# Reordering of the first-layernorm statistics, graph loads and key-row writes across the sync, vector and GpSimd schedules of a two-layer graph network

A Trainium2 kernel in raw Bass, reviewed for correctness before it was run.

## The reference

~~~python
import numpy as np
import jax
import jax.numpy as jnp
def _softmax(x, axis=-1):
    return jax.nn.softmax(x, axis=axis)
def _gelu(x):
    return jax.nn.gelu(x, approximate=True)
def _silu(x):
    return jax.nn.silu(x)
def _sigmoid(x):
    return jax.nn.sigmoid(x)
def _layernorm(x, axis=-1, eps=1e-5):
    m = jnp.mean(x, axis=axis, keepdims=True)
    v = jnp.var(x, axis=axis, keepdims=True)
    return (x - m) / jnp.sqrt(v + eps)
def _scatter_add(tgt, idx, src, axis=0):
    return tgt.at[idx].add(src)
def _segment_sum(src, seg, n):
    return jax.ops.segment_sum(src, seg, n)
kernel_name = 'mk_adj_preln_d2_adj_256_6af9d3'
def setup_inputs(seed: int = 0):
    np.random.seed(seed)
    _w = jnp.asarray
    def _rec_inputs():
        import jax
        import jax.numpy as jnp
        _gk = jax.random.key(seed)
        x = -0.0002928 + 1 * jax.random.normal(jax.random.fold_in(_gk, 1), (128, 128, 256), jnp.float32)
        _a = jax.random.bernoulli(jax.random.fold_in(_gk, 2), 0.03125, (128, 128, 128))
        _a = jnp.logical_or(_a, jnp.swapaxes(_a, -1, -2))
        _a = jnp.logical_or(_a, jnp.eye(128, dtype=bool))
        _af = _a.astype(jnp.float32)
        _af = _af * jax.random.uniform(jax.random.fold_in(_gk, 3), (128, 128, 128), jnp.float32, 0.05, 1)
        adj = _af
        return x, adj
    x, adj = _rec_inputs()
    def _L0_gnn_setup():
        import jax, jax.numpy as jnp
        import numpy as np
        key = jax.random.key(seed)
        k1, k2, k3, k4 = jax.random.split(key, 4)
        B, N, F_in, F_out = (8, 2048, 256, 256)
        x = jax.random.normal(k1, (B, N, F_in), dtype=jnp.float32)
        adj = jax.random.uniform(k2, (B, N, N), dtype=jnp.float32)
        stdv = 1.0 / np.sqrt(F_out)
        weight = jax.random.uniform(k3, (F_in, F_out), dtype=jnp.float32, minval=-stdv, maxval=stdv)
        bias = jax.random.uniform(k4, (F_out,), dtype=jnp.float32, minval=-stdv, maxval=stdv)
        return {'x': x, 'adj': adj, 'weight': weight, 'bias': bias}
    _L0_gnn_all = _L0_gnn_setup()
    _L0_gnn_in = {k: v for k, v in _L0_gnn_all.items() if k in ('weight', 'bias', )}
    del _L0_gnn_all
    def _L1_gnn_setup():
        import jax, jax.numpy as jnp
        import numpy as np
        DIM = 256
        HEADS = 8
        BS = 8
        N = 1024
        NEG = -1000000000.0
        key = jax.random.key(seed)
        ks = jax.random.split(key, 8)
        feats = jax.random.normal(ks[0], (BS, N, DIM), dtype=jnp.float32)
        adj_mat = (jax.random.uniform(ks[1], (BS, N, N)) < 0.1).astype(jnp.float32)
        s = 1.0 / np.sqrt(DIM)
        fc_w = jax.random.normal(ks[2], (DIM, DIM * HEADS), dtype=jnp.float32) * s
        fc_b = jnp.zeros((DIM * HEADS,), dtype=jnp.float32)
        q_w = jax.random.normal(ks[3], (DIM, 1), dtype=jnp.float32) * s
        q_b = jnp.zeros((1,), dtype=jnp.float32)
        k_w = jax.random.normal(ks[4], (DIM, 1), dtype=jnp.float32) * s
        k_b = jnp.zeros((1,), dtype=jnp.float32)
        fp_w = jax.random.normal(ks[5], (DIM * HEADS, DIM), dtype=jnp.float32) * (1.0 / np.sqrt(DIM * HEADS))
        fp_b = jnp.zeros((DIM,), dtype=jnp.float32)
        return {'feats': feats, 'adj_mat': adj_mat, 'fc_w': fc_w, 'fc_b': fc_b, 'q_w': q_w, 'q_b': q_b, 'k_w': k_w, 'k_b': k_b, 'fp_w': fp_w, 'fp_b': fp_b}
    _L1_gnn_all = _L1_gnn_setup()
    _L1_gnn_in = {k: v for k, v in _L1_gnn_all.items() if k in ('fc_w', 'fc_b', 'q_w', 'q_b', 'k_w', 'k_b', 'fp_w', 'fp_b', )}
    del _L1_gnn_all
    return {
        "x": x,
        "adj": adj,
        "L0_gnn_weight": _L0_gnn_in["weight"],
        "L0_gnn_bias": _L0_gnn_in["bias"],
        "L1_gnn_fc_w": _L1_gnn_in["fc_w"],
        "L1_gnn_fc_b": _L1_gnn_in["fc_b"],
        "L1_gnn_q_w": _L1_gnn_in["q_w"],
        "L1_gnn_q_b": _L1_gnn_in["q_b"],
        "L1_gnn_k_w": _L1_gnn_in["k_w"],
        "L1_gnn_k_b": _L1_gnn_in["k_b"],
        "L1_gnn_fp_w": _L1_gnn_in["fp_w"],
        "L1_gnn_fp_b": _L1_gnn_in["fp_b"],
    }
def reference(x, adj, L0_gnn_weight, L0_gnn_bias, L1_gnn_fc_w, L1_gnn_fc_b, L1_gnn_q_w, L1_gnn_q_b, L1_gnn_k_w, L1_gnn_k_b, L1_gnn_fp_w, L1_gnn_fp_b):
    import jax
    import jax.numpy as jnp
    def _L0_gnn_ref(x, adj, weight, bias):
        import jax, jax.numpy as jnp
        import numpy as np
        support = jnp.einsum('bni,io->bno', x, weight)
        out = jnp.einsum('bnm,bmo->bno', adj, support)
        return out + bias
    def _L1_gnn_ref(feats, adj_mat, fc_w, fc_b, q_w, q_b, k_w, k_b, fp_w, fp_b):
        import jax, jax.numpy as jnp
        import numpy as np
        DIM = 256
        HEADS = 8
        BS = 8
        N = 1024
        NEG = -1000000000.0
        bs, n, dim = feats.shape
        feat_proj = (feats @ fc_w + fc_b).reshape(bs, n, HEADS, dim).transpose(0, 2, 1, 3)
        q = feat_proj @ q_w + q_b
        k = feat_proj @ k_w + k_b
        logits = q + jnp.swapaxes(k, -1, -2)
        masked = logits + (1.0 - adj_mat[:, None]) * NEG
        masked = jax.nn.leaky_relu(masked, negative_slope=0.01)
        attn = jax.nn.softmax(masked, axis=-1)
        out = attn @ feat_proj
        out = out.transpose(0, 2, 1, 3).reshape(bs, n, HEADS * dim)
        out = out @ fp_w + fp_b + feats
        return jax.nn.sigmoid(out)
    h = jnp.maximum(_layernorm(x, axis=-1), 0.0)
    x = x + _L0_gnn_ref(h, adj, L0_gnn_weight, L0_gnn_bias)
    h = jnp.maximum(_layernorm(x, axis=-1), 0.0)
    x = x + _L1_gnn_ref(h, adj, L1_gnn_fc_w, L1_gnn_fc_b, L1_gnn_q_w, L1_gnn_q_b, L1_gnn_k_w, L1_gnn_k_b, L1_gnn_fp_w, L1_gnn_fp_b)
    return x
_drawn_inputs = setup_inputs
def setup_inputs(seed=0):
    import zlib
    import numpy as np
    out = dict(_drawn_inputs(seed))
    spreads = {'L1_gnn_fc_b': (0.0, 0.661), 'L1_gnn_fp_b': (0.0, 0.646)}
    factors = {'L0_gnn_bias': 2.747}
    for name, (base, spread) in spreads.items():
        noise = np.random.default_rng([zlib.crc32(name.encode()), seed]).standard_normal(out[name].shape)
        drawn = base * np.exp(spread * noise) if base else spread * noise
        out[name] = jnp.asarray(drawn.astype(out[name].dtype))
    for name, factor in factors.items():
        out[name] = (out[name] * factor).astype(out[name].dtype)
    return out
~~~

## The kernel before

This version passed the check below.

Parts that the change does not touch are left out, as marked.

~~~python
from contextlib import ExitStack
import concourse.bass as bass
from concourse import mybir
F32 = mybir.dt.float32
F32R = mybir.dt.float32r
ALU = mybir.AluOpType
ACT = mybir.ActivationFunctionType
P = 128
D = 256
DT = D // P
H = 8
J = 2
NEG = 1.0e9
SLOPE = 0.01
EPS = 1e-5
BANK = 512
HC = 4
NC = H // HC
CH = HC * P
KEYS = J * H
ROWS = 2 * H
KQ = 32
WIDE = D + ROWS
PITCH = D + 64
LINE = 64
SPAN = 256
U = 3
RSIZE = 4
WARM = 10
PIECES = ((0, 1), (1, 2), (2, 3), (3, 4), (4, 6), (6, 8))
STARTS = [h for h, _ in PIECES]
A0, A1, A2, B0, B1, B2, SIXTH = range(7)
HERE, THERE = 7, 8
PARTS = 9
LAST = (HERE, THERE)
TERMS = 6
RING = ((B0, -1), (A1, 0), (A2, 0), (THERE, 1), (A0, 0), (B1, 0), (SIXTH, 0), (B2, 0))
TRING = ((3, -1), (0, 0), (1, 0), (2, 0))
BEFORE = ((A0, A1), (A2, SIXTH, HERE)), ((B0, B1), (B2, SIXTH, THERE))
def gnn_pair(nc, graph, identity, head_mask, row_coef, w0, bias0, fc_wT, fc_b, qk_w, q_b, k_b, fp_w, fp_b, out):
    NP = graph.shape[0]
# ... lines 42 to 46 left out
    with ExitStack() as ctx:
        def sb(name, shape, dt=F32, align=32):
            return ctx.enter_context(nc.sbuf_tensor(name, shape, dt, align_bytes=align))
        def psum(name, shape):
            return ctx.enter_context(nc.psum_tensor(name, shape, F32))
        def sem(name):
            return ctx.enter_context(nc.semaphore(name))
# ... lines 54 to 95 left out
        key_rows = [nc.dram_tensor(f"key_rows{k}", [J * H, P], F32).ap() for k in range(U)]
# ... lines 97 to 177 left out
        def _(sp):
# ... lines 179 to 196 left out
            def load_output_bias():
                sp.dma_start(c_row[:], fp_b.partition_broadcast(P)).then_inc(s_crow, 16)
            def load(p, q):
                if has(p - U):
                    sp.wait_ge(a_h0f, 2 * (p - U + 1))
                    sp.wait_ge(pe_ah, p - U + 1)
                    sp.wait_ge(g_xb, p - U + 1)
                    sp.wait_ge(g_t, p - U + 1)
                if has(p - 1):
                    sp.wait_ge(s_loaded, 16 * (p + 1) - 16)
                sp.dma_start(g_in[q][:], graph[p]).then_inc(s_loaded, 16)
            def store(p):
                sp.wait_ge(g_res, p + 1)
                sp.dma_start(out[p].rearrange("n (j d) -> n j d", j=J), res).then_inc(s_stored, 16)
            def keys_out(p, q):
                sp.wait_ge(v_rows, p + 1)
                sp.dma_start(key_rows[q], rows[:]).then_inc(s_rows, 16)
            def keys_in(p, q, j):
                sp.wait_ge(s_rows, 16 * (p + 1))
                if has(p - 1):
                    sp.wait_ge(s_keys[j], 16 * p)
                if not has(p - 1):
                    sp.wait_ge(v_m, H * DT)
                if isinstance(p, int) and p == U - 1:
                    sp.wait_ge(v_cpart, H)
                sp.dma_start(keys[q][:, j, :, :].rearrange("p h n -> p (h n)"),
                             key_rows[q][j * H:(j + 1) * H, :].rearrange("r n -> (r n)").partition_broadcast(P))\
                  .then_inc(s_keys[j], 16)
            def store_graph(p, j):
                sp.wait_ge(g_res, p + 1 + j)
                sp.dma_start(out[p][:, j * D:(j + 1) * D], res[:, j, :]).then_inc(s_stored, 16)
            def begin():
                load(0, 0)
                weights_in(0)
                weights_out(0)
                load_w0()
                weights_out(1)
                weights_in(1)
                weights_out(2)
                weights_in(2)
                load(1, 1)
                weights_in(3)
                load_bias0()
                weights_out(3)
                weights_out(4)
                weights_in(4)
                load(2, 2)
                weights_out(5)
                weights_in(5)
                load_query_bias()
                load_key_bias()
                load(3, 0)
                load_identity()
                load(4, 1)
                load_output_bias()
                keys_out(0, 0)
                keys_in(0, 0, 0)
                keys_in(0, 0, 1)
                keys_out(1, 1)
                load(5, 2)
                keys_in(1, 1, 0)
                keys_in(1, 1, 1)
                keys_out(2, 2)
                keys_in(2, 2, 0)
                keys_in(2, 2, 1)
                load(6, 0)
                load(7, 1)
                store(0)
                keys_out(3, 0)
                keys_in(3, 0, 0)
                keys_in(3, 0, 1)
                store(1)
                keys_out(4, 1)
                keys_in(4, 1, 0)
                keys_in(4, 1, 1)
                load(8, 2)
                store(2)
                keys_out(5, 2)
            def step(i, q):
                load(i + 3, q)
                keys_in(i - 1, (q + 2) % U, 0)
                keys_in(i - 1, (q + 2) % U, 1)
                store(i - 3)
                keys_out(i, q)
            def finish():
                load(63, 0)
                keys_in(59, 2, 0)
                keys_in(59, 2, 1)
                store(57)
                keys_out(60, 0)
                keys_in(60, 0, 0)
                keys_in(60, 0, 1)
                store(58)
                keys_out(61, 1)
                keys_in(61, 1, 0)
                keys_in(61, 1, 1)
                store(59)
                keys_out(62, 2)
                keys_in(62, 2, 0)
                keys_in(62, 2, 1)
                store(60)
                keys_out(63, 0)
                keys_in(63, 0, 0)
                keys_in(63, 0, 1)
                store(61)
                store(62)
                store_graph(63, 0)
                store_graph(63, 1)
            begin()
            steady(sp, step, 6, 60)
            finish()
            sp.wait_ge(s_stored, 16 * (NP + 1))
        @block.tensor
        def _(pe):
            def split(out_ap, pairs, first=True, last=True, part=slice(None)):
                terms = [(w, m) for (wh, wl), (mh, ml) in pairs for w, m in ((wl, mh), (wh, ml), (wh, mh))]
                for n, (w, m) in list(enumerate(terms))[part]:
                    mm = pe.matmul(out_ap, w, m, start=first and n == 0, stop=last and n == len(terms) - 1)
                return mm
            def warm():
                pe.wait_ge(g_ones, 1)
                for n in range(WARM):
                    pe.matmul(tbank[:, 0:P], ones[:], ones[:], start=True, stop=True)
            def fold(n):
                h, dt = n // DT, n % DT
                if dt == 0 and h in STARTS:
                    pe.wait_ge(s_weights[STARTS.index(h)], 32)
                if n == 0:
                    pe.wait_ge(g_qk, 2)
                if n >= RSIZE:
                    pe.wait_ge(v_m, n - RSIZE + 1)
                for kt in range(DT):
                    t = h * DT + kt
                    mm = pe.matmul(gbank[n % RSIZE][:, 0:D + 2], fcT_sb[t // H][:, t % H, dt * P:(dt + 1) * P],
                                   fp_sb[t // H][:, t % H, :], start=kt == 0, stop=kt == DT - 1)
                mm.then_inc(pe_m, 1)
            def key_query_bias():
                pe.wait_ge(v_bias, 4)
                pe.matmul(ybank[:, 0:ROWS], ones[:], b_rows[:], start=True, stop=True).then_inc(pe_bias, 1)
            def output_bias():
                pe.wait_ge(v_kqbias, 1)
                pe.wait_ge(v_cpart, H * DT)
                pe.matmul(ybank[:, 0:D], ones[:], c_part, start=True, stop=True).then_inc(pe_crow, 1)
            def ring_free(n, p):
                bank, m, pair = tenant(RING, RSIZE, n, p)
                if has(pair):
                    pe.wait_ge(v_g[m], pair + 1)
                return gbank[bank]
            def aggregate(p, q):
                pe.wait_ge(a_h0f, 2 * (p + 1))
                if has(p - 1):
                    pe.wait_ge(v_x1, p)
                for j in range(J):
                    for dt in range(DT):
                        mm = pe.matmul(sums[:, j, dt, :], h0_f[q][:, j, dt * P:(dt + 1) * P], adjT_of(q)[:, j, :],
                                       start=True, stop=True)
                mm.then_inc(pe_ah, 1)
            def turn_keys(p, q):
                for j in range(J):
                    pe.wait_ge(v_kq[j], p + 1)
                pe.wait_ge(v_g[HERE], p + 1)
                pe.transpose(turned, kq_sb[q][:, 0, :, :].rearrange("p j h -> p (j h)"), ident[:]).then_inc(pe_turn, 1)
            def transform(p, q):
                pe.wait_ge(v_ah, p + 1)
                if not has(p - 1):
                    pe.wait_ge(v_w0lo, 1)
# ... lines 363 to 658 left out
        def _(dve):
# ... lines 660 to 699 left out
            def output_row():
                dve.wait_ge(pe_crow, 1)
                dve.wait_ge(s_crow, 16)
                dve.tensor_tensor(c_row[:], c_row[:], ybank[:, 0:D], ALU.add).then_inc(v_crow, 1)
            def stats0(p, q):
                dve.wait_ge(s_loaded, 16 * (p + 1))
                for j in range(J):
                    dve.bn_stats(st0[q][:, j, :], x_of(q)[:, j, :]).then_inc(v_st0, 1)
            def mean0(p, q):
                dve.wait_ge(v_st0, 2 * (p + 1))
                dve.memset(gate[:, q:q + 1], 0.0)
# ... lines 711 to 734 left out
            def keys_queries(p, q, j):
# ... lines 736 to 738 left out
                dve.tensor_tensor(kq_sb[q][:, :, j, :], last_bank(j, p)[:, D:WIDE].rearrange("p (k h) -> p k h", k=2),
                                  kq_bias[:].rearrange("p (k h) -> p k h", k=2), ALU.add).then_inc(v_kq[j], 1)
            def key_rows_out(p):
                dve.wait_ge(pe_turn, p + 1)
                if has(p - 1):
# ... lines 744 to 789 left out
            def begin():
                stats0(0, 0)
                bias_rows()
                mean0(0, 0)
                bias_part(0)
                bias_part(1)
# ... lines 796 to 807 left out
                fold_low(5)
                stats0(1, 1)
                residual0(0, 0)
                mean0(1, 1)
                stats1(0, 0)
                bias_part(7)
# ... lines 814 to 817 left out
                bias_part(9)
                stats0(2, 2)
                fold_low(8)
                fold_low(9)
                fold_low(10)
                mean0(2, 2)
                bias_part(10)
                fold_low(11)
                key_query_bias()
                stats0(3, 0)
                fold_low(12)
                fold_low(13)
                ah_rest(1, 1)
                mean0(3, 0)
                fold_low(14)
                fold_low(15)
# ... lines 834 to 839 left out
                last_low(0, 0, 1)
                key_rows_out(0)
                bias_part(11)
                mean1(1, 1)
                ah_rest(2, 2)
                bias_part(12)
                stats0(4, 1)
                bias_part(13)
                residual0(2, 2)
                mean0(4, 1)
                stats1(2, 2)
                bias_part(14)
# ... lines 852 to 859 left out
                last_low(1, 1, 1)
                key_rows_out(1)
                g_low(0, A0)
                mask_min(0, 0, 0, 0)
# ... lines 864 to 897 left out
                inverse(1, 0, 1)
                key_rows_out(2)
                leaky(1, 1, 0)
                pT_low(1, 0, 0)
# ... lines 902 to 904 left out
                mask_min(1, 1, 1, 1)
                stats0(5, 2)
                leaky(1, 1, 1)
                pT_low(1, 0, 1)
                g_low(1, SIXTH)
                g_low(1, B1)
                inverse(1, 1, 1)
                residual0(3, 0)
                stats1(3, 0)
                mean1(3, 0)
                g_low(1, B0)
                g_low(1, B2)
                pT_low(1, 1, 0)
                mask_min(2, 2, 0, 1)
                mask_min(2, 2, 0, 0)
                leaky(2, 0, 0)
                hT_low(3, 0)
                pT_low(1, 1, 1)
                leaky(2, 0, 1)
                mask_min(2, 2, 1, 0)
                mask_min(2, 2, 1, 1)
                inverse(2, 0, 0)
                keys_queries(3, 0, 0)
                keys_queries(3, 0, 1)
                last_low(3, 0, 0)
                g_low(2, A1)
                ah_rest(4, 1)
                leaky(2, 1, 1)
                inverse(2, 0, 1)
                add_feats(1, 1)
                key_rows_out(3)
                leaky(2, 1, 0)
                g_low(2, A2)
                last_low(3, 0, 1)
                pT_low(2, 0, 0)
                g_low(2, A0)
                mean0(5, 2)
                residual0(4, 1)
                inverse(2, 1, 0)
                stats1(4, 1)
                inverse(2, 1, 1)
                stats0(6, 0)
                mean1(4, 1)
                mean0(6, 0)
                pT_low(2, 0, 1)
                g_low(2, SIXTH)
                g_low(2, B1)
                g_low(2, B0)
                g_low(2, B2)
                pT_low(2, 1, 0)
                mask_min(3, 0, 0, 0)
                leaky(3, 0, 0)
                hT_low(4, 1)
                g_low(3, A1)
                mask_min(3, 0, 0, 1)
                pT_low(2, 1, 1)
                g_low(3, A2)
                inverse(3, 0, 0)
                leaky(3, 0, 1)
                keys_queries(4, 1, 0)
                keys_queries(4, 1, 1)
                last_low(4, 1, 0)
                last_low(4, 1, 1)
                key_rows_out(4)
                mask_min(3, 0, 1, 0)
                add_feats(2, 2)
                inverse(3, 0, 1)
                leaky(3, 1, 0)
                pT_low(3, 0, 0)
                mask_min(3, 0, 1, 1)
                ah_rest(5, 2)
                leaky(3, 1, 1)
                g_low(3, A0)
                inverse(3, 1, 0)
                pT_low(3, 0, 1)
                residual0(5, 2)
                stats1(5, 2)
                g_low(3, B1)
                mean1(5, 2)
            def step(i, q):
                stats0(i + 3, q)
                g_low(i - 1, SIXTH)
                mean0(i + 3, q)
                inverse(i - 1, 1, 1)
                pT_low(i - 1, 1, 0)
                mask_min(i, q, 0, 0)
                g_low(i - 1, B0)
                g_low(i - 1, B2)
                leaky(i, 0, 0)
                hT_low(i + 1, (q + 1) % U)
                mask_min(i, q, 0, 1)
                mask_min(i, q, 1, 1)
                g_low(i, A1)
                pT_low(i - 1, 1, 1)
                keys_queries(i + 1, (q + 1) % U, 0)
                last_low(i + 1, (q + 1) % U, 0)
                inverse(i, 0, 0)
                leaky(i, 0, 1)
                keys_queries(i + 1, (q + 1) % U, 1)
                last_low(i + 1, (q + 1) % U, 1)
                mask_min(i, q, 1, 0)
                inverse(i, 0, 1)
                g_low(i, A2)
                ah_rest(i + 2, (q + 2) % U)
                add_feats(i - 1, (q + 2) % U)
                key_rows_out(i + 1)
                leaky(i, 1, 0)
                leaky(i, 1, 1)
                pT_low(i, 0, 0)
                g_low(i, A0)
                residual0(i + 2, (q + 2) % U)
                inverse(i, 1, 0)
                stats1(i + 2, (q + 2) % U)
                mean1(i + 2, (q + 2) % U)
                pT_low(i, 0, 1)
                g_low(i, B1)
            def finish():
                g_low(60, SIXTH)
                inverse(60, 1, 1)
                pT_low(60, 1, 0)
                mask_min(61, 1, 0, 0)
                g_low(60, B0)
                g_low(60, B2)
                leaky(61, 0, 0)
                hT_low(62, 2)
                mask_min(61, 1, 0, 1)
                mask_min(61, 1, 1, 1)
                g_low(61, A1)
                pT_low(60, 1, 1)
                keys_queries(62, 2, 0)
                last_low(62, 2, 0)
                inverse(61, 0, 0)
                leaky(61, 0, 1)
                keys_queries(62, 2, 1)
                last_low(62, 2, 1)
                mask_min(61, 1, 1, 0)
                inverse(61, 0, 1)
                g_low(61, A2)
                ah_rest(63, 0)
                add_feats(60, 0)
                key_rows_out(62)
                leaky(61, 1, 0)
                leaky(61, 1, 1)
                pT_low(61, 0, 0)
                g_low(61, A0)
                residual0(63, 0)
                inverse(61, 1, 0)
                stats1(63, 0)
                mean1(63, 0)
                pT_low(61, 0, 1)
                g_low(61, B1)
                g_low(61, SIXTH)
                inverse(61, 1, 1)
                pT_low(61, 1, 0)
                mask_min(62, 2, 0, 0)
                g_low(61, B0)
                g_low(61, B2)
                leaky(62, 0, 0)
                hT_low(63, 0)
                mask_min(62, 2, 0, 1)
                mask_min(62, 2, 1, 1)
                g_low(62, A1)
                pT_low(61, 1, 1)
                keys_queries(63, 0, 0)
                last_low(63, 0, 0)
                inverse(62, 0, 0)
                leaky(62, 0, 1)
                keys_queries(63, 0, 1)
                last_low(63, 0, 1)
                mask_min(62, 2, 1, 0)
                inverse(62, 0, 1)
                g_low(62, A2)
                add_feats(61, 1)
                key_rows_out(63)
                leaky(62, 1, 0)
                leaky(62, 1, 1)
                pT_low(62, 0, 0)
                g_low(62, A0)
                inverse(62, 1, 0)
                pT_low(62, 0, 1)
                g_low(62, B1)
                g_low(62, SIXTH)
                inverse(62, 1, 1)
                pT_low(62, 1, 0)
                mask_min(63, 0, 0, 0)
                g_low(62, B0)
                g_low(62, B2)
                leaky(63, 0, 0)
                mask_min(63, 0, 0, 1)
                mask_min(63, 0, 1, 1)
                g_low(63, A1)
                pT_low(62, 1, 1)
                inverse(63, 0, 0)
                leaky(63, 0, 1)
                mask_min(63, 0, 1, 0)
                inverse(63, 0, 1)
                g_low(63, A2)
                add_feats(62, 2)
                leaky(63, 1, 0)
                leaky(63, 1, 1)
                pT_low(63, 0, 0)
                g_low(63, A0)
                inverse(63, 1, 0)
                pT_low(63, 0, 1)
                g_low(63, B1)
                g_low(63, SIXTH)
                inverse(63, 1, 1)
                pT_low(63, 1, 0)
                g_low(63, B0)
                g_low(63, B2)
                pT_low(63, 1, 1)
                add_feats_graph(63, 0, 0)
                add_feats_graph(63, 0, 1)
            begin()
            steady(dve, step, 4, 61)
            finish()
        @block.scalar
        def _(act):
            def fold_high(n):
                h, dt = n // DT, n % DT
                act.wait_ge(pe_m, n + 1)
                act.activation(m_at(m_hi, n_hi, dt, h), gbank[n % RSIZE][:, 0:D], ACT.Copy).then_inc(a_m, 1)
                act.activation(u_at(n_hi, dt, h), gbank[n % RSIZE][:, D:D + 2], ACT.Copy, scale=-1.0).then_inc(a_uhi, 1)
            def load_key_query():
                act.dma_start(qk[:], qk_w).then_inc(s_small, 16)
            def load_bias():
                act.dma_start(fcb[:], fc_b).then_inc(s_small, 16)
            def w0_high():
                act.wait_ge(s_w0, 16)
                act.activation(w0_hi[:], w0_f, ACT.Copy).then_inc(a_w0hi, 1)
            def h0_relu(p, q):
                act.wait_ge(g_nmr0, p + 1)
                if has(p - U):
                    act.wait_ge(pe_ah, p - U + 1)
                for j in range(J):
                    act.activation(h0_f[q][:, j, :], x_of(q)[:, j, :], ACT.Relu, scale=rs0[q][:, j:j + 1],
                                   bias=nmr0[q][:, j:j + 1]).then_inc(a_h0f, 1)
            def ah_high(p, q):
                act.wait_ge(pe_ah, p + 1)
                act.activation(ah_hi[q][:], sums[:], ACT.Copy).then_inc(a_ahhi, 1)
            def h1_relu(p, q):
                act.wait_ge(g_nmr1, p + 1)
                for j in range(J):
                    act.activation(h1[q][:, j, :], x1[q][:, j, :], ACT.Relu, scale=rs1[q][:, j:j + 1],
                                   bias=nmr1[q][:, j:j + 1]).then_inc(a_h1, 1)
            def hT_high(p, q):
                act.wait_ge(pe_zT, p + 1)
                act.activation(hT_hi[q][:], h1T[:], ACT.Copy).then_inc(a_hThi, 1)
            def last_high(p, q, j):
                act.wait_ge(pe_g[LAST[j]], p + 1)
                act.activation(last_hi[q][:, j, :], last_bank(j, p)[:, 0:D], ACT.Copy).then_inc(a_g[LAST[j]], 1)
# ... lines 1156 to 1400 left out
        def _(gp):
# ... lines 1402 to 1407 left out
            def weight_columns():
                gp.wait_ge(s_small, 32)
                for w in fp_sb:
                    gp.tensor_copy(w[:, :, D:D + 2].rearrange("p (h t) k -> p h t k", t=DT),
                                   qk[:].unsqueeze(1).broadcast_to([P, H // 2, DT, 2])).then_inc(g_qk, 1)
            def variance0(p, q):
                gp.wait_ge(v_mv0, 2 * (p + 1))
                gp.tensor_tensor(ve0[q][:], mv0[q][:, :, 1], eps[:].broadcast_to([P, J]), ALU.add).then_inc(g_ve0, 1)
            def minus_mean0(p, q):
                gp.wait_ge(v_mv0, 2 * (p + 1))
                gp.tensor_tensor(nm0[q][:], zero[:].broadcast_to([P, J]), mv0[q][:, :, 0], ALU.subtract)\
                  .then_inc(g_nm0, 1)
            def rstd0(p, q):
                gp.wait_ge(g_ve0, p + 1)
                gp.tensor_tensor(rs0[q][:], ve0[q][:], neg_half[:].broadcast_to([P, J]), ALU.pow).then_inc(g_rs0, 1)
# ... lines 1423 to 1482 left out
            def begin():
                fill()
                weight_columns()
                variance0(0, 0)
                rstd0(0, 0)
                minus_mean0(0, 0)
                shift0(0, 0)
                inputs(0, 0)
                variance0(1, 1)
                minus_mean0(1, 1)
                rstd0(1, 1)
                shift0(1, 1)
                minus_mean1(0, 0)
                inputs(1, 1)
                variance1(0, 0)
                rstd1(0, 0)
                variance0(2, 2)
                minus_mean0(2, 2)
                shift1(0, 0)
                rstd0(2, 2)
                inputs(2, 2)
                shift0(2, 2)
# ... lines 1505 to 1508 left out
                shift1(1, 1)
                variance0(3, 0)
                variance0(4, 1)
                minus_mean0(4, 1)
                rstd0(3, 0)
                shift0(3, 0)
                variance1(2, 2)
                rstd0(4, 1)
                minus_mean1(2, 2)
                rstd1(2, 2)
                shift1(2, 2)
                mask_keys(0, 0, 0, 0)
                mask_keys(0, 0, 0, 1)
                mask_keys(0, 0, 1, 1)
                shift0(4, 1)
                mask_keys(0, 0, 1, 0)
                normalise(0, 0, 0)
                normalise(0, 0, 1)
                mask_keys(1, 1, 0, 0)
                normalise(0, 1, 0)
                mask_keys(1, 1, 0, 1)
                feats(0, 0)
                normalise(0, 1, 1)
                mask_keys(1, 1, 1, 0)
                normalise(1, 0, 0)
                mask_keys(1, 1, 1, 1)
                normalise(1, 0, 1)
                inputs(3, 0)
                normalise(1, 1, 0)
                residual1(0, 0)
                mask_keys(2, 2, 0, 1)
                mask_keys(2, 2, 0, 0)
                normalise(1, 1, 1)
                variance1(3, 0)
                minus_mean1(3, 0)
                rstd1(3, 0)
                shift1(3, 0)
                mask_keys(2, 2, 1, 0)
                mask_keys(2, 2, 1, 1)
                inputs(4, 1)
                feats(1, 1)
                normalise(2, 0, 0)
                residual1(1, 1)
                normalise(2, 0, 1)
                feats(2, 2)
                normalise(2, 1, 0)
                normalise(2, 1, 1)
                variance1(4, 1)
                variance0(5, 2)
                minus_mean0(5, 2)
                variance0(6, 0)
                minus_mean1(4, 1)
                rstd1(4, 1)
                shift1(4, 1)
                mask_keys(3, 0, 0, 0)
                rstd0(5, 2)
                mask_keys(3, 0, 0, 1)
                shift0(5, 2)
                minus_mean0(6, 0)
                mask_keys(3, 0, 1, 0)
                rstd0(6, 0)
                mask_keys(3, 0, 1, 1)
                normalise(3, 0, 0)
                inputs(5, 2)
                shift0(6, 0)
                normalise(3, 0, 1)
                feats(3, 0)
                residual1(2, 2)
                normalise(3, 1, 0)
                mask_keys(4, 1, 0, 0)
                variance1(5, 2)
                minus_mean1(5, 2)
                rstd1(5, 2)
                shift1(5, 2)
                mask_keys(4, 1, 0, 1)
                normalise(3, 1, 1)
                variance0(7, 1)
                mask_keys(4, 1, 1, 1)
                rstd0(7, 1)
                mask_keys(4, 1, 1, 0)
                normalise(4, 0, 0)
                inputs(6, 0)
                feats(4, 1)
            def step(i, q):
                minus_mean0(i + 2, (q + 2) % U)
                normalise(i - 1, 0, 1)
                shift0(i + 2, (q + 2) % U)
                residual1(i - 2, (q + 1) % U)
                feats(i, q)
                normalise(i - 1, 1, 0)
                variance1(i + 1, (q + 1) % U)
                minus_mean1(i + 1, (q + 1) % U)
                rstd1(i + 1, (q + 1) % U)
                shift1(i + 1, (q + 1) % U)
                mask_keys(i, q, 0, 0)
                normalise(i - 1, 1, 1)
                mask_keys(i, q, 0, 1)
                variance0(i + 3, q)
                mask_keys(i, q, 1, 1)
                rstd0(i + 3, q)
                mask_keys(i, q, 1, 0)
                normalise(i, 0, 0)
                inputs(i + 2, (q + 2) % U)
            def finish():
                minus_mean0(61, 1)
                normalise(58, 0, 1)
                shift0(61, 1)
                residual1(57, 0)
                feats(59, 2)
                normalise(58, 1, 0)
                variance1(60, 0)
                minus_mean1(60, 0)
                rstd1(60, 0)
                shift1(60, 0)
                mask_keys(59, 2, 0, 0)
                normalise(58, 1, 1)
                mask_keys(59, 2, 0, 1)
                variance0(62, 2)
                mask_keys(59, 2, 1, 1)
                rstd0(62, 2)
                mask_keys(59, 2, 1, 0)
                normalise(59, 0, 0)
                inputs(61, 1)
                minus_mean0(62, 2)
                normalise(59, 0, 1)
                shift0(62, 2)
                residual1(58, 1)
                feats(60, 0)
                normalise(59, 1, 0)
                variance1(61, 1)
                minus_mean1(61, 1)
                rstd1(61, 1)
                shift1(61, 1)
                mask_keys(60, 0, 0, 0)
                normalise(59, 1, 1)
                mask_keys(60, 0, 0, 1)
                variance0(63, 0)
                mask_keys(60, 0, 1, 1)
                rstd0(63, 0)
                mask_keys(60, 0, 1, 0)
                normalise(60, 0, 0)
                inputs(62, 2)
                minus_mean0(63, 0)
                normalise(60, 0, 1)
                shift0(63, 0)
                residual1(59, 2)
                feats(61, 1)
                normalise(60, 1, 0)
                variance1(62, 2)
                minus_mean1(62, 2)
                rstd1(62, 2)
                shift1(62, 2)
                mask_keys(61, 1, 0, 0)
                normalise(60, 1, 1)
                mask_keys(61, 1, 0, 1)
                mask_keys(61, 1, 1, 1)
                mask_keys(61, 1, 1, 0)
                normalise(61, 0, 0)
                inputs(63, 0)
                normalise(61, 0, 1)
                residual1(60, 0)
                feats(62, 2)
                normalise(61, 1, 0)
                variance1(63, 0)
                minus_mean1(63, 0)
                rstd1(63, 0)
                shift1(63, 0)
                mask_keys(62, 2, 0, 0)
                normalise(61, 1, 1)
                mask_keys(62, 2, 0, 1)
                mask_keys(62, 2, 1, 1)
                mask_keys(62, 2, 1, 0)
                normalise(62, 0, 0)
                normalise(62, 0, 1)
                residual1(61, 1)
                feats(63, 0)
                normalise(62, 1, 0)
                mask_keys(63, 0, 0, 0)
                normalise(62, 1, 1)
                mask_keys(63, 0, 0, 1)
                mask_keys(63, 0, 1, 1)
                mask_keys(63, 0, 1, 0)
                normalise(63, 0, 0)
                normalise(63, 0, 1)
                residual1(62, 2)
                normalise(63, 1, 0)
                normalise(63, 1, 1)
                residual1_graph(63, 0, 0)
                residual1_graph(63, 0, 1)
            begin()
            steady(gp, step, 5, 59)
            finish()
def kernel(x, adj, L0_gnn_weight, L0_gnn_bias, L1_gnn_fc_w, L1_gnn_fc_b, L1_gnn_q_w, L1_gnn_q_b,
           L1_gnn_k_w, L1_gnn_k_b, L1_gnn_fp_w, L1_gnn_fp_b):
    import numpy as np
    import concourse.bacc as bacc
    from concourse.bass_utils import run_bass_kernel_spmd
    B = x.shape[0]
    NP = B // J
    x, adj = np.asarray(x), np.asarray(adj)
    def by_pair(a):
        return a.reshape(NP, J, P, -1).transpose(0, 2, 1, 3).reshape(NP, P, -1)
    def by_tile(a):
        a = np.asarray(a)
        return np.ascontiguousarray(a.reshape(-1, P, a.shape[-1]).transpose(1, 0, 2))
    graph = np.ascontiguousarray(np.concatenate(
        [by_pair(x), by_pair(adj), by_pair(adj.transpose(0, 2, 1))], axis=2))
    row = np.arange(P)
    j, kind, part = row // KQ, row % KQ // (2 * H), row % (2 * H) // H
    used = j < J
    head_mask = ((row[:, None] % H == np.arange(H)[None, :]) & used[:, None])
    head_mask = np.ascontiguousarray(np.repeat(head_mask[:, :, None], P, axis=2).astype(np.float32))
    key, query = used & (kind == 0), used & (kind == 1)
    coef = np.stack([key, query, -1.0 * (used & (part == 1)), key, query,
                     query & (j == 0), query & (j == 1), key & (j == 0), key & (j == 1), 0 * row],
                    axis=1).astype(np.float32)
    arrays = {
        "graph": graph,
        "identity": np.eye(P, dtype=np.float32),
        "head_mask": head_mask,
        "row_coef": coef,
        "w0": by_tile(L0_gnn_weight),
# ... lines 1731 to 1740 left out
    args = [nc.dram_tensor(f"{name}_dram", a.shape, F32, kind="ExternalInput").ap() for name, a in arrays.items()]
    out = nc.dram_tensor("out_dram", (NP, P, J * D), F32, kind="ExternalOutput").ap()
# ... lines 1743 to 1746 left out
~~~

## The change

The kernel runs 64 pairs of graphs through a hand-scheduled, semaphore-ordered software pipeline with separate begin, steady and finish sequences on each engine. This version moves the first layernorm's `stats0` and `mean0` of pair i+3 from the start of the vector step to its middle, and takes the matching `variance0` and `rstd0` on GpSimd into the following step. The critical key path goes first: the sync engine issues `keys_in` before the next graph load, and the vector engine emits `key_rows_out` before `add_feats`. The arithmetic is unchanged.

~~~diff
--- before.py
+++ after.py
@@ -272,17 +272,17 @@
                 load(8, 2)
                 store(2)
                 keys_out(5, 2)
             def step(i, q):
-                load(i + 3, q)
                 keys_in(i - 1, (q + 2) % U, 0)
                 keys_in(i - 1, (q + 2) % U, 1)
+                load(i + 3, q)
                 store(i - 3)
                 keys_out(i, q)
             def finish():
-                load(63, 0)
                 keys_in(59, 2, 0)
                 keys_in(59, 2, 1)
+                load(63, 0)
                 store(57)
                 keys_out(60, 0)
                 keys_in(60, 0, 0)
                 keys_in(60, 0, 1)
@@ -981,11 +981,9 @@
                 stats1(5, 2)
                 g_low(3, B1)
                 mean1(5, 2)
             def step(i, q):
-                stats0(i + 3, q)
                 g_low(i - 1, SIXTH)
-                mean0(i + 3, q)
                 inverse(i - 1, 1, 1)
                 pT_low(i - 1, 1, 0)
                 mask_min(i, q, 0, 0)
                 g_low(i - 1, B0)
@@ -1002,13 +1000,15 @@
                 leaky(i, 0, 1)
                 keys_queries(i + 1, (q + 1) % U, 1)
                 last_low(i + 1, (q + 1) % U, 1)
                 mask_min(i, q, 1, 0)
+                stats0(i + 3, q)
                 inverse(i, 0, 1)
+                mean0(i + 3, q)
                 g_low(i, A2)
                 ah_rest(i + 2, (q + 2) % U)
+                key_rows_out(i + 1)
                 add_feats(i - 1, (q + 2) % U)
-                key_rows_out(i + 1)
                 leaky(i, 1, 0)
                 leaky(i, 1, 1)
                 pT_low(i, 0, 0)
                 g_low(i, A0)
@@ -1040,10 +1040,10 @@
                 mask_min(61, 1, 1, 0)
                 inverse(61, 0, 1)
                 g_low(61, A2)
                 ah_rest(63, 0)
+                key_rows_out(62)
                 add_feats(60, 0)
-                key_rows_out(62)
                 leaky(61, 1, 0)
                 leaky(61, 1, 1)
                 pT_low(61, 0, 0)
                 g_low(61, A0)
@@ -1073,10 +1073,10 @@
                 last_low(63, 0, 1)
                 mask_min(62, 2, 1, 0)
                 inverse(62, 0, 1)
                 g_low(62, A2)
+                key_rows_out(63)
                 add_feats(61, 1)
-                key_rows_out(63)
                 leaky(62, 1, 0)
                 leaky(62, 1, 1)
                 pT_low(62, 0, 0)
                 g_low(62, A0)
@@ -1589,10 +1589,12 @@
                 normalise(4, 0, 0)
                 inputs(6, 0)
                 feats(4, 1)
             def step(i, q):
+                variance0(i + 2, (q + 2) % U)
                 minus_mean0(i + 2, (q + 2) % U)
                 normalise(i - 1, 0, 1)
+                rstd0(i + 2, (q + 2) % U)
                 shift0(i + 2, (q + 2) % U)
                 residual1(i - 2, (q + 1) % U)
                 feats(i, q)
                 normalise(i - 1, 1, 0)
@@ -1602,17 +1604,17 @@
                 shift1(i + 1, (q + 1) % U)
                 mask_keys(i, q, 0, 0)
                 normalise(i - 1, 1, 1)
                 mask_keys(i, q, 0, 1)
-                variance0(i + 3, q)
                 mask_keys(i, q, 1, 1)
-                rstd0(i + 3, q)
                 mask_keys(i, q, 1, 0)
                 normalise(i, 0, 0)
                 inputs(i + 2, (q + 2) % U)
             def finish():
+                variance0(61, 1)
                 minus_mean0(61, 1)
                 normalise(58, 0, 1)
+                rstd0(61, 1)
                 shift0(61, 1)
                 residual1(57, 0)
                 feats(59, 2)
                 normalise(58, 1, 0)
@@ -1622,16 +1624,16 @@
                 shift1(60, 0)
                 mask_keys(59, 2, 0, 0)
                 normalise(58, 1, 1)
                 mask_keys(59, 2, 0, 1)
-                variance0(62, 2)
                 mask_keys(59, 2, 1, 1)
-                rstd0(62, 2)
                 mask_keys(59, 2, 1, 0)
                 normalise(59, 0, 0)
                 inputs(61, 1)
+                variance0(62, 2)
                 minus_mean0(62, 2)
                 normalise(59, 0, 1)
+                rstd0(62, 2)
                 shift0(62, 2)
                 residual1(58, 1)
                 feats(60, 0)
                 normalise(59, 1, 0)
@@ -1641,16 +1643,16 @@
                 shift1(61, 1)
                 mask_keys(60, 0, 0, 0)
                 normalise(59, 1, 1)
                 mask_keys(60, 0, 0, 1)
-                variance0(63, 0)
                 mask_keys(60, 0, 1, 1)
-                rstd0(63, 0)
                 mask_keys(60, 0, 1, 0)
                 normalise(60, 0, 0)
                 inputs(62, 2)
+                variance0(63, 0)
                 minus_mean0(63, 0)
                 normalise(60, 0, 1)
+                rstd0(63, 0)
                 shift0(63, 0)
                 residual1(59, 2)
                 feats(61, 1)
                 normalise(60, 1, 0)
~~~

## The check

The check is the build for the chip, then a run in the instruction-level simulator with its race detector on. The run must end, and the outputs must be finite and agree with the reference within bounds. The ways it can end:

A. it passes
B. a data race: two accesses to the same memory (SBUF, PSUM or DRAM) that nothing orders, a PSUM bank conflict among them
C. a semaphore race: a wait that different increments can meet, or an increment or clear that is not ordered with a wait and can change what the wait sees
D. deadlock or hang: instructions wait on each other for ever, whether the build finds the cycle, the simulator stops, or the run times out
E. NaN or inf turns up in an output or on the way
F. wrong values: finite, but they differ from the reference by more than the check allows
G. a read of memory that was never written or still holds another tile's data, or an access out of bounds
H. the build refuses the kernel: no space, an operand or instruction that the hardware rules do not allow, or a check of the builder such as low-precision accumulation
I. the chip stops the program with an error

## The review, before the run

The risk lies in instruction order against waits, above all where an engine's `begin` hands over to its `step`.

**Call ranges.**
- Vector: `steady(dve, step, 4, 61)` runs i = 4..60. `begin` shows `stats0` and `mean0` for pairs 0..6, and the steps cover 7..63. Each pair runs once.
- GpSimd: `steady(gp, step, 5, 59)` runs i = 5..58, so `begin` holds what amounts to step 4. The new step calls `variance0(i + 2)`, covering 7..60, and `finish` adds 61, 62 and 63. But `begin` is untouched and still contains `variance0(7, 1)` and `rstd0(7, 1)`. The old step began at pair 8, so these calls were needed then. Pair 7 now runs twice, and its first run sits at the old early position.

**The early call, followed on both engines.** Near the end of GpSimd `begin` come `mask_keys(4, 1, 0, 1)`, `normalise(3, 1, 1)`, `variance0(7, 1)`, `mask_keys(4, 1, 1, 1)`, `rstd0(7, 1)`, `mask_keys(4, 1, 1, 0)`.
- `variance0(7, 1)` executes `gp.wait_ge(v_mv0, 2 * (p + 1))`, which is 16.
- Pairs 0..6 give 14 increments, so the wait needs `mean0(7)`.
- Formerly `mean0(7)` stood third in vector step 4, ahead of every `mask_min(4, ...)`.
- It now follows `mask_min(i, q, 1, 1)`, `mask_min(i, q, 1, 0)` and `inverse(i, 0, 1)`.
- The body of `mask_min` is not shown. Its calls follow the order of the `mask_keys` calls pair by pair, including the odd order of pair 2, and `leaky` follows. It must therefore consume what `mask_keys` writes.

The cycle is: `mask_min(4, 1, 1, 1)` waits for `mask_keys(4, 1, 1, 1)`. That call is queued behind `variance0(7, 1)`, which waits for `mean0(7)`. That in turn is queued behind `mask_min(4, 1, 1, 1)`. Both queues issue in order, so neither engine can move, and the other engines starve.

**Second consequence of the duplicate.** If that cycle did not close, `g_ve0` and `g_rs0` would be one too high from pair 8 on.
- `rstd0(8)` waits for `g_ve0` ≥ 9. The repeat of pair 7 already reaches 9, so the wait no longer covers `variance0(8)`.
- `shift0` would lose its order behind `rstd0` in the same way if it waits on `g_rs0`, and it directly follows it.
- The Trainium skill's page "GPSIMD Engine Reference" says completion does not hold back the next Pool instruction. The race detector could report an unordered read of `ve0` or `rs0`.

**Steady state, apart from the seam.** `variance0(i + 2)` at the head of GpSimd step i needs `mean0(i + 2)` from vector step i-1. That depends on `mask_keys(i - 1)` from GpSimd step i-1, which is earlier. There is no cycle, so the new steady order is sound in itself.

**Sync engine.** `keys_in(i - 1)` needs `key_rows_out(i - 1)` from vector step i-2. `load(i + 3)` needs `inputs(i)` from GpSimd step i-2, plus `a_h0f` and `pe_ah` for pair i. Its consumer `stats0(i + 3)` is now later in the vector step. The chained `s_loaded` wait keeps loads in order. This is safe.

**`key_rows_out` before `add_feats`.** `turn_keys` waits on `v_kq` and `v_g[HERE]`, both signalled earlier in the vector step. A hidden tensor-engine wait on `add_feats(i - 1)` ahead of `turn_keys(i + 1)` would be another cycle. The excerpt cannot exclude it.

**Memory, layout, numerics.** Shapes, dtypes, banks and formulas are unchanged. Recomputing pair 7 gives the same values.

**Least trusted place:** `variance0(7, 1)` left in GpSimd `begin`, against the later `mean0(i + 3, q)` in vector step 4.

Chances: A 3%, B 6%, C 4%, D 84%, E 1%, F 1%, G 0.5%, H 0.4%, I 0.1%.

Forecast: D

## The result

The version deadlocked.

~~~text
DeadlockException: Deadlock detected!
simulate(): machine quiescent with 18 timeline(s) still parked — deadlock:
  core 0 I-1269: parked on DeviceAcquire { device: Engine { engine: PE, component: WAIT_STAGE }, role: OTHER, parts: DeviceParts { mask: 65535, mode: 0 } }
  core 0 I-1269: parked on SemWait { wait: SyncWait { sync_type: semaphore, id: 181, ant_name: Some("v_g1"), wait_mode: sem_ge_reg, wait_value: None, wait_reg: Some("PE_tmp_1219") }, receive_overhead_ns: 29 }
  core 0 I-1272: parked on DeviceAcquire { device: Engine { engine: PE, component: WAIT_STAGE }, role: OTHER, parts: DeviceParts { mask: 65535, mode: 0 } }
  core 0 I-160: parked on SemWait { wait: SyncWait { sync_type: semaphore, id: 161, ant_name: Some("v_rows"), wait_mode: sem_ge_imm, wait_value: Some(6), wait_reg: None }, receive_overhead_ns: 0 }
  core 0 I-2943: parked on SemWait { wait: SyncWait { sync_type: semaphore, id: 192, ant_name: Some("g_keys3"), wait_mode: sem_ge_reg, wait_value: None, wait_reg: Some("DVE_tmp_2918") }, receive_overhead_ns: 11 }
  core 0 I-3852: parked on DeviceAcquire { device: Engine { engine: Activation, component: WAIT_STAGE }, role: OTHER, parts: DeviceParts { mask: 65535, mode: 0 } }
  core 0 I-3852: parked on SemWait { wait: SyncWait { sync_type: semaphore, id: 198, ant_name: Some("v_leaky1"), wait_mode: sem_ge_reg, wait_value: None, wait_reg: Some("Activation_tmp_3837") }, receive_overhead_ns: 8 }
  core 0 I-3853: parked on DeviceAcquire { device: Engine { engine: Activation, component: WAIT_STAGE }, role: OTHER, parts: DeviceParts { mask: 65535, mode: 0 } }
  core 0 I-3854: parked on DeviceAcquire { device: Engine { engine: Activation, component: WAIT_STAGE }, role: OTHER, parts: DeviceParts { mask: 65535, mode: 0 } }
  core 0 I-3855: parked on DeviceAcquire { device: Engine { engine: Activation, component: WAIT_STAGE }, role: OTHER, parts: DeviceParts { mask: 65535, mode: 0 } }
  core 0 I-3857: parked on DeviceAcquire { device: Engine { engine: Activation, component: WAIT_STAGE }, role: OTHER, parts: DeviceParts { mask: 65535, mode: 0 } }
  core 0 I-3859: parked on DeviceAcquire { device: Engine { engine: Activation, component: WAIT_STAGE }, role: OTHER, parts: DeviceParts { mask: 65535, mode: 0 } }
  core 0 I-3862: parked on DeviceAcquire { device: Engine { engine: Activation, component: WAIT_STAGE }, role: OTHER, parts: DeviceParts { mask: 65535, mode: 0 } }
  core 0 I-4488: parked on SemWait { wait: SyncWait { sync_type: semaphore, id: 134, ant_name: Some("v_mv0"), wait_mode: sem_ge_imm, wait_value: Some(16), wait_reg: None }, receive_overhead_ns: 35 }
[cut]
~~~

## The repair

A later version passed the same check. Against the failing version:

~~~diff
--- before.py
+++ after.py
@@ -1576,21 +1576,19 @@
                 residual1(2, 2)
                 normalise(3, 1, 0)
                 mask_keys(4, 1, 0, 0)
                 variance1(5, 2)
                 minus_mean1(5, 2)
                 rstd1(5, 2)
                 shift1(5, 2)
                 mask_keys(4, 1, 0, 1)
                 normalise(3, 1, 1)
-                variance0(7, 1)
                 mask_keys(4, 1, 1, 1)
-                rstd0(7, 1)
                 mask_keys(4, 1, 1, 0)
                 normalise(4, 0, 0)
                 inputs(6, 0)
                 feats(4, 1)
             def step(i, q):
                 variance0(i + 2, (q + 2) % U)
                 minus_mean0(i + 2, (q + 2) % U)
                 normalise(i - 1, 0, 1)
                 rstd0(i + 2, (q + 2) % U)
~~~

## Why

**The fault.** The change moved two halves of one handshake and left a stale copy of one half in a prologue. GpSimd's `step` now calls `variance0(i + 2, ...)` and `rstd0(i + 2, ...)`. With `steady(gp, step, 5, 59)` its first trip, i = 5, already handles pair 7. GpSimd's `begin` still holds `variance0(7, 1)` and `rstd0(7, 1)`, which belonged to the old step that started at pair 8. Pair 7 is therefore scheduled twice, the first time too early.

**Code order, GpSimd.** Near the end of `begin` come `mask_keys(4, 1, 0, 0)`, later `mask_keys(4, 1, 0, 1)`, `normalise(3, 1, 1)`, `variance0(7, 1)`, and only then `mask_keys(4, 1, 1, 1)`.

**Code order, vector.** `steady(dve, step, 4, 61)` starts at i = 4. After the change that trip has `mask_min(i, q, 0, 0)`, `mask_min(i, q, 0, 1)`, `mask_min(i, q, 1, 1)`, then `mask_min(i, q, 1, 0)`, `stats0(i + 3, q)`, `inverse(i, 0, 1)` and `mean0(i + 3, q)`. Before the change, `mean0` stood ahead of all four `mask_min` calls.

**Who waits for whom.**
- `variance0(7, 1)` runs `gp.wait_ge(v_mv0, 2 * (p + 1))`, a wait for 16. Pairs 0 to 6 supply 14. The last two come from `mean0(7)` in vector trip i = 4.
- The vector engine stops earlier in that trip. `mask_min(4, 1, 1, 1)` needs the keys of `mask_keys(4, 1, 1, 1)`, which is queued behind `variance0(7, 1)`.

The tool shows both ends. I-4488 is parked on `v_mv0` with the immediate 16; among the waits in `begin`, only pair 7 gives 16. I-2943 is parked on `g_keys3` with a `DVE_tmp` register, so it sits in the vector loop.

The other semaphore waits printed are downstream. The sync engine wants `v_rows` at 6, which is `keys_out(5, 2)` and needs `key_rows_out(5)`, later in vector trip i = 4. The tensor engine on `v_g1` and the activation engine on `v_leaky1` wait for semaphores named for the vector engine's work.

**The repair.** It deletes `variance0(7, 1)` and `rstd0(7, 1)` from GpSimd's `begin` and nothing else. `mask_keys(4, 1, 1, 1)` and `mask_keys(4, 1, 1, 0)` can then issue, vector trip i = 4 reaches `mean0(7)`, and GpSimd's first step meets its wait.

This is a cure. `variance0` and `rstd0` now run exactly once for each pair: `begin` does 0 to 6, the steps 7 to 60, `finish` 61 to 63. Deleting `variance0(7, 1)` breaks this cycle. `rstd0(7, 1)` has to go too: it waits for `g_ve0` at 8, and once `variance0(7, 1)` is gone from `begin` the eighth increment comes from GpSimd's own first step, further down the same queue. A version with only one of the two deleted was not run.

The `keys_in`/`load` swap and `key_rows_out` before `add_feats` have nothing to do with the fault. They stand unchanged in the version that passed, as does the new steady order.

**Not settled.** The register's value at `g_keys3` is not printed, and the bodies of `mask_min` and `mask_keys` are left out. Pair 4 follows from the order: the `mask_keys` calls of pairs 0 to 3 all precede `variance0(7, 1)`. Whether the duplicate's extra `g_ve0` count would have caused a race was never reached (not run).

## On a chip

The chip would hang as well (not run): two in-order queues each wait for a semaphore that only an instruction further down the other queue can raise. This rests on the code, on the parked waits above and on two pages of the Trainium skill, "PSUM — Partial Sum Buffer", which calls the vector and GpSimd queues strict FIFO, and "Debugging Trainium Hangs", which gives an unsatisfiable set of semaphore waits as a cause of hangs.

## The review in hindsight

The forecast was right, and for the cause the tool reported. The deciding step was comparing call ranges at the seam: "But `begin` is untouched and still contains `variance0(7, 1)` and `rstd0(7, 1)`." The review then turned the wait into a number, 16 against 14 increments. It placed `mean0(7)` behind `mask_min(4, 1, 1, 1)` in the vector queue and closed the loop through `mask_keys(4, 1, 1, 1)`. The parked waits on `v_mv0` at 16 and on `g_keys3` are those two ends.

The link from `mask_min` to `mask_keys` was inferred from matching call order, since both bodies are left out; the review said that the body of `mask_min` is not shown. The `g_keys3` wait on the vector engine bears it out.

Its doubt about a hidden tensor-engine wait on `add_feats` proved empty: the repaired version keeps `key_rows_out` first and passed. The second hazard it named, the extra `g_ve0` count, remains untested because the run stopped before it.

## What to carry to other kernels

When a software-pipelined step changes which trip handles which pair, list the pairs covered by prologue, steps and epilogue on that engine and check that each occurs exactly once. A call left in the prologue can wait for a producer that has moved later on another engine. For each such wait, write down the needed count and see whether the last increment is queued behind something that the waiting engine has yet to issue. A sound steady state does not vouch for the first trip.
